# A change to a kernel

A Trainium2 kernel in raw Bass. Each change is traced through the code before it is run; then its result is given, and at the end why.

## The inputs

From the reference program:

~~~python
kernel_name = 'mk_perceiver_d1_seqx_r2_6ea839'
~~~

The reference program's inputs, by name, type and shape:

~~~text
x: float32 [1, 512, 512]
ctx_1024: float32 [1, 8192, 512]
L0_xattn_Wq: float32 [512, 512]
L0_xattn_Wk: float32 [512, 512]
L0_xattn_Wv: float32 [512, 512]
L0_xattn_gru_wi: float32 [1536, 512]
L0_xattn_gru_wh: float32 [1536, 512]
L0_xattn_gru_bi: float32 [1536]
L0_xattn_gru_bh: float32 [1536]
L0_xattn_slot_norm_w: float32 [512]
L0_xattn_input_norm_w: float32 [512]
L0_attn_w_qkv: float32 [1536, 512]
L0_attn_w_out: float32 [512, 512]
L0_attn_q_norm_w: float32 [32]
L0_attn_k_norm_w: float32 [32]
L0_ffn_proj_w: float32 [6, 512]
L0_ffn_anchors: float32 [6, 6]
L0_ffn_routing_temp: float32 []
L0_ffn_w1: float32 [6, 512, 256]
L0_ffn_w2: float32 [6, 256, 512]
~~~

## The kernel

This version passes the check below. Parts that the changes do not touch are left out, as marked.

~~~python
from contextlib import ExitStack
import numpy as np
import concourse.bass as bass
from concourse import mybir
F32 = mybir.dt.float32
F16 = mybir.dt.float16
BF16 = mybir.dt.bfloat16
ALU = mybir.AluOpType
ACT = mybir.ActivationFunctionType
AX = mybir.AxisListType
P = 128
D = 512
C = D // P
K = 512
TT = K // P
# ... lines 16 to 19 left out
ITERS = 3
H = 16
HD = D // H
HG = H // 4
# ... lines 24 to 29 left out
SCALE = float(D) ** -0.5
# ... lines 31 to 36 left out
QK_UNITS = C
# ... lines 38 to 54 left out
S_MAX = 2.0 ** 14
# ... lines 56 to 65 left out
def slot_kernel(nc, x, ctx, wq, wk, wv, wi_t, wh_u, win_b, small, half, wqkv_t, wout_t, w1_t, w2,
                proj_t, out):
    stack = ExitStack()
    with stack:
        def sb(name, shape, dt=F32):
            return stack.enter_context(nc.sbuf_tensor(name, shape, dt))
        def sem(name):
            return stack.enter_context(nc.semaphore(name))
        pt_dram = nc.dram_tensor("pt_scratch", (NT, P, 2 * C * P), F16, kind="Internal").ap()
        wu_dram = nc.dram_tensor("weight_units", (UNITS, P, 2 * C * P), F16, kind="Internal").ap()
        pn = sb("pn", [P, NT * 2 * D], F16)
        pt = sb("pt", [P, RING, 2, C, P], F16)
        cx = sb("cx", [P, RING, D])
        wr = sb("wr", [P, WRING, 2, C, P], F16)
        h32 = sb("h32", [P, C, K])
        hs = sb("hs", [P, 2, C, K], F16)
# ... lines 82 to 91 left out
        st = sb("st", [P, 128])
# ... lines 93 to 96 left out
        def pn_tile(t, part):
            return pn[:, bass.ds(t * (2 * D) + part * D, D)]
        def pn_w(t, part, c):
            return pn[:, bass.ds(t * (2 * D) + part * D + c * P, P)]
# ... lines 101 to 103 left out
        base = NT * D
        GU = C * P
# ... lines 106 to 113 left out
        wiT = take(C * 3 * D).rearrange("p (c e) -> p c e", c=C)
        wv_s = take(C * D).rearrange("p (c e) -> p c e", c=C)
        wq_s = take(C * D).rearrange("p (c e) -> p c e", c=C)
        wk_s = take(C * D).rearrange("p (c e) -> p c e", c=C)
        wqk = take(C * D).rearrange("p (c e) -> p c e", c=C)
        winb = take(D)
        x_s = take(TT * D).rearrange("p (t d) -> p t d", t=TT)
        assert base >= 4 * D
# ... lines 122 to 125 left out
        att_t = region(0, 4 * GU).bitcast(F16).rearrange("p (g i a t) -> p g i a t", g=HG, i=TT, a=2)
        att16 = region(4 * GU, 4 * GU).bitcast(F16).rearrange("p (g i a d) -> p g i a d", g=HG, i=TT, a=2)
        att32 = [region((8 + n) * GU, GU).rearrange("p (i d) -> p i d", i=TT) for n in range(2)]
        TAIL_W = TAIL_UNITS * GU
        vals = [region(TAIL_W + i * TT * D, TT * D).rearrange("p (t d) -> p t d", t=TT) for i in range(6)]
        x1, xn, xnT, q_n, k_n, v_n = vals
        assert TAIL_W + 6 * TT * D <= NT * D
# ... lines 133 to 135 left out
        ka = region(TAIL_W + 3 * TT * D, 2 * TT * D).bitcast(F16).rearrange("p (h t) -> p h t", t=K)
        hs_flat, qu_flat = (b[:, :, :, :].rearrange("p a c k -> p (a c k)") for b in (hs, qu))
        h32_flat = h32[:, :, :].rearrange("p c k -> p (c k)")
        ea_flat = ea[:, :, :].rearrange("p a k -> p (a k)")
        v_high = region(TAIL_W + 5 * TT * D, TT * H * VW // 2).bitcast(F16).rearrange("p (t h d) -> p t h d", t=TT, h=H)
        v_low16 = hs_flat[:, 0:TT * D].rearrange("p (t h d) -> p t h d", t=TT, h=H)
        e32 = (region(TAIL_W + 2 * TT * D, PCOLS), qu_flat.bitcast(F32)[:, 0:PCOLS])
# ... lines 143 to 145 left out
        qk3 = [ea_flat[:, n * 768:(n + 1) * 768].bitcast(F16).rearrange("p (h a d) -> p h a d", h=H, a=3) for n in range(2)]
        rope_t = wr[:, :, :, :, :].bitcast(F32).rearrange("p s a c k -> p (s a c k)")[:, 0:7 * D].rearrange("p (s d) -> p s d", s=7)
        banks = stack.enter_context(nc.psum_tensor("banks", [P, 8 * 512], F32))
        ps_all = banks[:, :]
        ps = [ps_all[:, i * 512:(i + 1) * 512] for i in range(8)]
# ... lines 151 to 159 left out
        vec = sem("vec_step")
# ... lines 161 to 197 left out
        x1_in = sem("x1_in")
        y_set, out_stored = sem("y_set"), sem("out_stored")
        back_turned, xn_set, xn_turned = (sem(n) for n in ("back_turned", "xn_set", "xn_turned"))
        PASSES = ((0, 3, 0), (3, 6, 1), (6, 9, 2), (9, 10, 3))
        def tail_src(k, g, j):
# ... lines 203 to 205 left out
            return w[j * P:(j + 1) * P, bass.ds((g - first) * D, D)] if k < 3 else w[j * P:(j + 1) * P, :]
        TAIL_SET = 6
# ... lines 208 to 212 left out
        s_mm, s_max, m_set, m_turned, m_kept = (
            sem(n) for n in ("s_mm", "s_max", "m_set", "m_turned", "m_kept"))
        st_mm, e_set, p_high, p_low_first, pv_mm, att_set, att_high, att_low = (
            sem(n) for n in ("st_mm", "e_set", "p_high", "p_low_first", "pv_mm", "att_set", "att_high", "att_low"))
        att_in = [sem(f"att_in{g}") for g in range(HG)]
# ... lines 218 to 221 left out
        qk3_high, qk3_low, qk_turned, qk_kept = (sem(n) for n in ("qk3_high", "qk3_low", "qk_turned", "qk_kept"))
        v_high_set, v_low_set, tail_set = (sem(n) for n in ("v_high_set", "v_low_set", "tail_set"))
        o_mm = sem("o_mm")
        z_mm, router_exps, l_sub, w_set, w_turned, wT_kept = (
            sem(n) for n in ("z_mm", "router_exps", "l_sub", "w_set", "w_turned", "wT_kept"))
        h_mm, h_act, wb_mm, hw_set, y_mm = (sem(n) for n in ("h_mm", "h_act", "wb_mm", "hw_set", "y_mm"))
        LEAD_T = 3
        LEAD_S = RING
        pickers_set = sem("pickers_set")
        xh_high, xh_low = sem("xh_high"), sem("xh_low")
# ... lines 232 to 237 stand in the diff
        slot_stats = diag[:, 0, 0:2 * TT * 6].rearrange("p (i k s) -> p i k s", i=TT, k=2)
        rb16 = rb[0:W3, 0:K // 2].bitcast(F16)
# ... lines 240 to 245 stand in the diff
        H_BANK = [(ps[4], ps[5], ps[1], ps[2])[q] if q < 4 else ps[4 + q % 2] for q in range(12)]
        O_BANK = (ps[4], ps[5], ps[6], ps[3])
        T_BANK = (ps[4:8], (ps[0], ps[1], ps[2], ps[7]))
        GELU = (ea[:, 0], ea[:, 1], qu_flat.bitcast(F32)[:, 0:K], qu_flat.bitcast(F32)[:, K:2 * K])
        S_BANK = ps[4:7]
        ST_BANK = ps[0:3]
        PV_BANK = (ps[3], ps[7])
        def qk_halves(n, half):
            i = n % TT
# ... lines 255 to 276 left out
        def _(sp):
# ... lines 278 to 285 left out
            for gt in range(3):
                if gt == 2:
                    sp.dma_start(x_s, x[0].rearrange("(t p) d -> p t d", p=P)).then_inc(x_in, 16)
                e = slice(gt * D, (gt + 1) * D)
# ... lines 290 to 293 left out
            def load_ctx(g, j):
                sp.dma_start(cx[:, j, :], ctx_v[:, bass.ds((g * RING + j) * D, D)]).then_inc(cx_in[j], 16)
# ... lines 296 to 309 left out
            def turn_tile(g, j):
# ... lines 311 to 315 left out
                sp.dma_start_transpose(pt[:, j].rearrange("p a c e -> p (a c) e"), pn[:, bass.ds((g * RING + j) * (2 * D), 2 * D)])                    .then_inc(pt_in[j], 16)
# ... lines 317 to 350 left out
            for w in range(2):
                sp.dma_start(aw[:, w * HD:(w + 1) * HD],
# ... lines 353 to 368 left out
            load_units(2, 0, QK_UNITS)
            sp.wait_ge(cx_sq, NT + TAIL_UNITS)
            tiles(sp, lambda g, j: load_pt(2, g, j), 0, 1)
            for first, last, k in PASSES:
                def load_split(g, j):
                    load_pt(2, g, j)
                    sp.wait_ge(part_low, NT + g * RING + j - (2 * RING - 1))
                    sp.dma_start(cx[:, j, :], tail_src(k, g - 1, j)).then_inc(cx_in[j], 16)
                tiles(sp, load_split, first + 1, last + 1)
# ... lines 378 to 384 stand in the diff
                sp.wait_ge(y_set, i + 1)
                sp.dma_start(out[0, i * P:(i + 1) * P, :], x1[:, i]).then_inc(out_stored, 16)
            sp.wait_ge(out_stored, 16 * TT)
        @block.gpsimd
        def _(pool):
            pool.memset(ones[:, :], 1.0).then_inc(ones_set, 1)
            pool.memset(st[:, 0:1], -0.5).then_inc(ones_set, 1)
            pool.memset(st[:, 1:2], EPS / S_X ** 2).then_inc(ones_set, 1)
            pool.memset(st[:, 2:3], EPS).then_inc(ones_set, 1)
            pool.memset(aw[:, 80:84], 0.0).then_inc(ones_set, 1)
# ... lines 395 to 401 left out
            def iteration(it, first):
# ... lines 403 to 406 left out
                def row_scale(g, j):
                    pool.wait_ge(cx_sq, g * RING + j + 1)
                    pool.tensor_tensor(st[:, 44 + j:45 + j], st[:, 40 + j:41 + j], st[:, 1:2], ALU.add).then_inc(cx_ms, 1)
# ... lines 410 to 423 left out
                if it == 1:
                    for first_g, last_g, k in PASSES:
                        def add_square(g, j):
# ... lines 427 to 429 left out
                            pool.tensor_tensor(aw[:, 80 + k:81 + k], aw[:, 80 + k:81 + k], aw[:, 84 + j:85 + j], ALU.add)\
# ... lines 431 to 433 left out
                    power(aw[:, 88:92], aw[:, 92:96], 4, pool_pow)
# ... lines 435 to 441 left out
            pool.dma_start(x1, x[0].rearrange("(t p) d -> p t d", p=P)).then_inc(x1_in, 16)
# ... lines 443 to 445 left out
            power(aw[:, 65:66], aw[:, 66:67], 1, aw_pow)
            pool.wait_ge(aw_pow, 1)
            for n in range(4):
                pool.memset(ka[96:P, 4 * n:4 * n + 4], S_MAX).then_inc(tail_set, 1)
            pool.wait_ge(tail_set, 4)
            pool.memset(v_high[:, :, :, HD:HD + 1], 1.0).then_inc(tail_set, 1)
            pool.memset(junk[:, :], 0.0).then_inc(tail_set, 1)
            pool.wait_ge(tail_set, TAIL_SET)
# ... lines 454 to 458 left out
            def head_add(n):
                pool.wait_ge(qk_raw, n + 1)
                rot = rope_t[:, n % 2]
                pool.tensor_tensor(rot, rot, rope_t[:, SWAP[n % 2]], ALU.add).then_inc(qk_rot, 1)
            def head_scale(n):
# ... lines 464 to 466 left out
                rot = rope_t[:, n % 2].rearrange("p (h d) -> p h d", h=H)
                pool.tensor_tensor(rot, rot, rope_t[:, 5, o + 32:o + 32 + H].unsqueeze(2).to_broadcast([P, H, HD]), ALU.mult)\
                    .then_inc(qk_set, 1)
            def head_low(n):
# ... lines 471 to 473 left out
                pool.tensor_tensor(qk3[n % 2][:, :, at], rope_t[:, n % 2].rearrange("p (h d) -> p h d", h=H),
                                   qk3[n % 2][:, :, 0], ALU.subtract).then_inc(qk3_low, 1)
            for n in range(2 * TT):
                if n == 0:
                    head_add(0)
                head_scale(n)
                if n + 1 < 2 * TT:
                    head_add(n + 1)
                head_low(n)
            def low_p(h):
                a, b = P_SPAN[1]
                pool.wait_ge(e_set, 2 * h + 2)
                pool.wait_ge(p_high, 2 * h + 2)
# ... lines 487 to 494 stand in the diff
            def split_high(dst, src, scale, done):
                act.activation(dst, src, ACT.Copy, scale=scale).then_inc(done, 1)
            def square_slots(c):
                act.activation(slot_squares[c], h32[:, c], ACT.Square).then_inc(slot_sq, 1)
            act.wait_ge(consts_in, 64)
            act.wait_ge(wqk_kept, C)
            act.activation(ea[:, :, :], wqk, ACT.Square, accum_out=st[:, 20:21]).then_inc(wqk_sq, 1)
            def put_slots():
                for c in range(C):
# ... lines 504 to 506 left out
                    split_high(hs[:, 0, c], h32[:, c], S_X, slots_high)
# ... lines 508 to 540 left out
            def iteration(it, first):
# ... lines 542 to 548 left out
                def square_unit(g, j):
# ... lines 550 to 552 left out
                    act.activation(junk[:, :], cx[:, j, :], ACT.Square, accum_out=aw[:, 84 + j:85 + j]).then_inc(cx_sq, 1)
                def unit_half(g, j):
# ... lines 555 to 557 left out
                    act.activation(pn_tile(n, 0), cx[:, j, :], ACT.Copy, scale=aw[:, 92 + k:93 + k]).then_inc(part_high, 1)
                def square(g, j):
                    act.wait_ge(cx_in[j], 16 * g + 16)
                    act.activation(junk[:, :], cx[:, j, :], ACT.Square, scale=D ** -0.5 / S_X, accum_out=st[:, 40 + j:41 + j]).then_inc(cx_sq, 1)
# ... lines 562 to 611 left out
                def high_slots(c):
                    split_high(hs[:, 0, c], h32[:, c], S_X, slots_high)
# ... lines 614 to 649 left out
            def head_high(n):
# ... lines 651 to 653 left out
                src = rope_t[:, n % 2].rearrange("p (h d) -> p h d", h=H).unsqueeze(2).to_broadcast([P, H, 2, HD])
                to = qk3[n % 2][:, :, 0:3:2] if n < TT else qk3[n % 2][:, :, 0:2]
                act.activation(to, src, ACT.Copy).then_inc(qk3_high, 1)
            def keep_qk(n):
                act.wait_ge(qk_turned, n + 1)
                act.activation(*qk_halves(n, 1), ACT.Copy).then_inc(qk_kept_up, 1)
            act.wait_ge(aw_step, 3)
            head_squares(0)
            for n in range(2 * TT):
                act.wait_ge(head_sum, n + 1)
                if n >= 2:
                    act.wait_ge(head_r, n - 1)
                o = (n % 2) * 64
                act.activation(rope_t[:, 5, o + 16:o + 16 + H], rope_t[:, 5, o:o + H], ACT.Sqrt, scale=1 / HD,
                               bias=st[:, 78:79]).then_inc(head_rms, 1)
                if n + 1 < 2 * TT:
                    head_squares(n + 1)
# ... lines 671 to 683 stand in the diff
                act.wait_ge(st_mm, 2 * h + g + 1)
                if h >= 2:
                    act.wait_ge((p_low_first, p_low_rest)[g], h - 1)
                act.activation(e32[h % 2][:, a:b], src, ACT.Exp, bias=aw[:, 68:69], scale=aw[:, 67:68]).then_inc(e_set, 1)
                if h >= 2:
                    act.wait_ge(pv_mm, h - 1)
                act.activation(p_hi[h % 2][:, a:b], src, ACT.Exp, bias=aw[:, 68:69], scale=aw[:, 67:68]).then_inc(p_high, 1)
            def att_halves(g):
                act.wait_ge(att_set, 4 * (g + 1))
                act.activation(att16[:, g, :, 0], att32[g % 2], ACT.Copy).then_inc(att_high, 1)
            for h in range(H):
# ... lines 695 to 698 left out
            att_halves(HG - 1)
# ... lines 700 to 728 left out
        def _(dve):
            count = [0]
            def step(ins):
                count[0] += 1
                ins.then_inc(vec, 1)
                dve.wait_ge(vec, count[0])
            def split_low(dst, src, scale, high, done):
                dve.scalar_tensor_tensor(dst, src, scale, high, ALU.mult, ALU.subtract).then_inc(done, 1)
            def post(ins):
                count[0] += 1
                ins.then_inc(vec, 1)
            def layer_norm(src, dst, done):
                for i in range(TT):
                    post(dve.bn_stats(st[:, 96 + 6 * i:102 + 6 * i], src[:, i]))
                dve.wait_ge(vec, count[0])
                for i in range(TT):
                    post(dve.bn_aggr(st[:, 120 + 2 * i:122 + 2 * i], st[:, 96 + 6 * i:102 + 6 * i]))
                dve.wait_ge(vec, count[0])
                dve.tensor_scalar(st[:, 8:12], st[:, 121:128:2], LN_EPS, None, ALU.add).then_inc(ln_stats, 1)
                dve.wait_ge(pool_pow, 1)
                for i in range(TT):
                    dve.tensor_scalar(dst[:, i], src[:, i], st[:, 120 + 2 * i:121 + 2 * i], st[:, 12 + i:13 + i],
                                      ALU.subtract, ALU.mult).then_inc(done, 1)
            def layer_norm_by_tile(src, dst, powers, done, tile_stats, follow):
                def norm(i):
                    dve.wait_ge(pool_pow, powers + i + 1)
                    dve.tensor_scalar(dst[:, i], src[:, i], st[:, 120 + 2 * i:121 + 2 * i], st[:, 12 + i:13 + i],
                                      ALU.subtract, ALU.mult).then_inc(done, 1)
                for i in range(TT):
                    tile_stats(i)
                    dve.tensor_scalar(st[:, 8 + i:9 + i], st[:, 121 + 2 * i:122 + 2 * i], LN_EPS, None, ALU.add)\
# ... lines 760 to 775 left out
            step(dve.tensor_tensor(gb[:, 0:8], sm[:, BI:BI + 8], sm[:, BH:BH + 8], ALU.add))
            step(dve.tensor_scalar(gb[:, 0:8], gb[:, 0:8], 0.5, None, ALU.mult))
            step(dve.tensor_scalar(gb[:, 8:12], sm[:, BH + 8:BH + 12], 0.5, None, ALU.mult))
            for c in range(C):
                dve.wait_ge(slots_high, c + 1)
                split_low(hs[:, 1, c], h32[:, c], S_X, hs[:, 0, c], slots_low)
            dve.wait_ge(norm_sum, 1)
            dve.tensor_scalar(st[:, 16:17], ps[0][:, 0:1], S_W ** -2, TINY, ALU.mult, ALU.add).then_inc(norm_in, 1)
# ... lines 784 to 791 left out
            def add_squares(b):
                sq = slot_squares
                dve.wait_ge(slot_sq, (C - 1) * (b + 1))
                dve.tensor_tensor(sq[0], sq[0], sq[1], ALU.add).then_inc(slot_sq_sum, 1)
                dve.wait_ge(slot_sq_sum, 4 * b + 1)
                dve.tensor_tensor(sq[0], sq[0], sq[2], ALU.add).then_inc(slot_sq_sum, 1)
            def add_last_square(b):
# ... lines 799 to 801 left out
                dve.tensor_tensor(sq[0], sq[0], sq[C - 1], ALU.add).then_inc(slot_sq_sum, 1)
# ... lines 803 to 818 left out
            def tail_tables():
                dve.wait_ge(consts_in, 96)
                dve.tensor_tensor(aw[:, 0:HD], aw[:, 0:HD], aw[:, HD:2 * HD], ALU.mult).then_inc(aw_step, 1)
                dve.wait_ge(aw_step, 1)
                step(dve.tensor_tensor(aw[:, HD:2 * HD], aw[:, 0:HD], aw[:, 0:HD], ALU.mult))
                step(dve.reduce_sum(aw[:, 64:65], aw[:, HD:2 * HD], AX.X))
                dve.tensor_scalar(aw[:, 65:66], aw[:, 64:65], S_QK ** -2, TINY, ALU.mult, ALU.add).then_inc(aw_step, 1)
                cos_t = sm[:, COS:COS + TT * HD].rearrange("p (t d) -> p t d", t=TT)
                sin_t = sm[:, SIN:SIN + TT * HD].rearrange("p (t d) -> p t d", t=TT)
                post(dve.tensor_scalar(tab[:, 2], cos_t, S_QK, None, ALU.mult))
                post(dve.tensor_scalar(tab[:, 3], sin_t, S_QK, None, ALU.mult))
                dve.wait_ge(aw_pow, 1)
                step(dve.tensor_scalar(aw[:, 0:HD], aw[:, 0:HD], aw[:, 66:67], None, ALU.mult))
                w_row = aw[:, 0:HD].unsqueeze(1).to_broadcast([P, TT, HD])
                post(dve.tensor_tensor(tab[:, 0], cos_t, w_row, ALU.mult))
                post(dve.tensor_tensor(tab[:, 1], sin_t, w_row, ALU.mult))
                post(dve.memset(aw[:, 68:69], S_P_LN))
                step(dve.reciprocal(aw[:, 69:70], aw[:, 66:67]))
                dve.tensor_scalar(aw[:, 67:68], aw[:, 69:70], ATT_SCALE / S_QK, None, ALU.mult).then_inc(vec, 1)
                count[0] += 1
                step(dve.reciprocal(aw[:, 72:76], aw[:, 92:96]))
                step(dve.tensor_scalar(st[:, 76:77], aw[:, 92:93], S_X, None, ALU.mult))
                step(dve.reciprocal(st[:, 77:78], st[:, 76:77]))
                step(dve.tensor_scalar(aw[:, 70:71], st[:, 77:78], aw[:, 75:76], 1 / S_V, ALU.mult, ALU.mult))
                step(dve.tensor_scalar(st[:, 4:5], aw[:, 73:74], 1 / S_X, None, ALU.mult))
                step(dve.tensor_scalar(st[:, 5:6], aw[:, 93:94], 1 / (32 * S_R), None, ALU.mult))
                step(dve.tensor_scalar(st[:, 6:7], aw[:, 73:74], aw[:, 74:75], 32.0, ALU.mult, ALU.mult))
                dve.tensor_scalar(st[:, 78:79], st[:, 76:77], st[:, 76:77], EPS, ALU.mult, ALU.mult).then_inc(aw_step, 1)
            def iteration(it, first):
                final = it == ITERS - 1
# ... lines 849 to 861 left out
                dve.tensor_scalar(st[:, 32:36], RED[:, 0:TT], 1 / D, EPS, ALU.mult, ALU.add).then_inc(sum_in, 1)
# ... lines 863 to 866 left out
                def query_low(f):
                    dve.wait_ge(move_high, 2 * C * it + f + 1)
                    dve.tensor_tensor(qu[:, 1, f], ea[:, f], qu[:, 0, f], ALU.subtract).then_inc(move_low, 1)
                if first:
                    dve.wait_ge(norm_sum, 2)
                    dve.tensor_scalar(st[:, 17:18], ps[3][:, 0:1], S_W ** -2, TINY, ALU.mult, ALU.add).then_inc(norm_in, 1)
# ... lines 873 to 887 left out
                def weights(g, j):
# ... lines 889 to 894 left out
                    dve.scalar_tensor_tensor(ah[:, b, 1], ea[:, b], st[:, 92 + b:93 + b], ah[:, b, 0], ALU.mult, ALU.subtract)\
                        .then_inc(attn_low, 1)
                    dve.wait_ge(acc_done, T + it + 2)
                    dve.scalar_tensor_tensor(acc[:, :], ea[:, b], st[:, 92 + b:93 + b], acc[:, :], ALU.mult, ALU.add)\
# ... lines 899 to 921 left out
                else:
                    def unit_low(g, j):
                        n = (g - 1) * RING + j
                        dve.wait_ge(part_high, NT + n + 1)
                        split_low(pn_tile(n, 1), cx[:, j], aw[:, 92 + k:93 + k], pn_tile(n, 0), part_low)
# ... lines 927 to 930 left out
                    if it == 1:
                        tiles(dve, plain, 0, NG - 1)
                        for j in range(RING):
                            plain(NG - 1, j)
                            if j == 1:
                                dve.wait_ge(norm_sum, 3)
                                dve.tensor_scalar(aw[:, 88:92], ps[6][:, 0:4], S_W ** -2, TINY, ALU.mult, ALU.add)\
# ... lines 938 to 945 left out
                dve.tensor_scalar(st[:, 32:36], RED[:, 0:TT], EPS * S_A, None, ALU.add).then_inc(gate_step, 1)
# ... lines 947 to 950 left out
                def update_low(c):
                    dve.wait_ge(move_high, 2 * C * it + C + c + 1)
                    dve.tensor_tensor(qu[:, 1, c], ea[:, c], qu[:, 0, c], ALU.subtract).then_inc(move_low, 1)
                for c in range(C):
                    dve.tensor_tensor(ea[:, c], U[c][:, :], rb[:, :], ALU.mult).then_inc(move_kept, 1)
                    if c >= 1:
                        update_low(c - 1)
                update_low(C - 1)
                if final:
                    tail_tables()
                def low_slots(c):
                    dve.wait_ge(slots_high, C * (it + 1) + c + 1)
                    split_low(hs[:, 1, c], h32[:, c], S_X, hs[:, 0, c], slots_low)
                for a in range(C):
# ... lines 965 to 970 stand in the diff
                    dve.wait_ge(gate_step, GATE_STEPS * it + 4 * a + 3)
                    dve.scalar_tensor_tensor(ea[:, 2], ea[:, 0], 1.0, ea[:, 2], ALU.add, ALU.mult).then_inc(gate_step, 1)
                    dve.wait_ge(gate_step, GATE_STEPS * it + 4 * a + 4)
# ... lines 974 to 987 stand in the diff
                        low_slots(2)
                        add_squares(it + 1)
                    dve.wait_ge(tanh_n, n + 1)
                    dve.tensor_tensor(ea[:, 2], h32[:, a], ea[:, 3], ALU.subtract).then_inc(gate_step, 1)
                    dve.wait_ge(gate_step, GATE_STEPS * it + 4 * a + 5)
                    dve.wait_ge(tanh_z, n + 1)
                    dve.scalar_tensor_tensor(ea[:, 2], ea[:, 1], 1.0, ea[:, 2], ALU.add, ALU.mult).then_inc(gate_step, 1)
                    dve.wait_ge(gate_step, GATE_STEPS * it + 4 * a + 6)
                    dve.scalar_tensor_tensor(h32[:, a], ea[:, 2], 0.5, ea[:, 3], ALU.mult, ALU.add).then_inc(h_new, 1)
                if not final:
# ... lines 998 to 1001 left out
            def slot_tile_stats(i):
                dve.wait_ge(back_turned, TT + i + 1)
                step(dve.tensor_tensor(x1[:, i, D - P:D], x1[:, i, D - P:D], ps[4 + i][:, D - P:D], ALU.add))
                step(dve.bn_stats(slot_stats[:, i, 1], x1[:, i, D - P:D]))
                step(dve.bn_aggr(st[:, 120 + 2 * i:122 + 2 * i], slot_stats[:, i]))
# ... lines 1007 to 1010 left out
            layer_norm_by_tile(x1, xn, 4, xn_set, slot_tile_stats, lambda i: low_x(0, i))
            def rotate(n):
                i, w = n % TT, n // TT
                src = ps[n % 4][:, :]
                cos = tab[:, 2 * w, i].unsqueeze(1).to_broadcast([P, H, HD])
                sn = tab[:, 2 * w + 1, i].rearrange("p (s d) -> p s d", s=2)
                sh = src.rearrange("p (h s d) -> p h s d", h=H, s=2)
                sw = rope_t[:, SWAP[n % 2]].rearrange("p (h s d) -> p h s d", h=H, s=2)
# ... lines 1019 to 1021 left out
                dve.tensor_tensor(rot.rearrange("p (h d) -> p h d", h=H), src.rearrange("p (h d) -> p h d", h=H),
                                  cos, ALU.mult)
                for s in range(2):
                    ins = dve.tensor_tensor(sw[:, :, s], sh[:, :, 1 - s], sn[:, s].unsqueeze(1).to_broadcast([P, H, HD // 2]),
                                            ALU.mult)
                ins.then_inc(qk_raw, 1)
            def head_norm(n):
                dve.wait_ge(rope_sq, n + 1)
                dve.reduce_sum(rope_t[:, 5, (n % 2) * 64:(n % 2) * 64 + H],
                               rope_t[:, 3 + n % 2].rearrange("p (h d) -> p h d", h=H), AX.X).then_inc(head_sum, 1)
            def keep_qk(n):
                dve.wait_ge(qk_turned, n + 1)
                dve.tensor_copy(*qk_halves(n, 0)).then_inc(qk_kept, 1)
            def low_v(i):
                dve.wait_ge(v_high_set, i + 1)
                dve.scalar_tensor_tensor(v_low16[:, i], ps[i][:, :].rearrange("p (h d) -> p h d", h=H), S_V,
                                         v_high[:, i, :, 0:HD], ALU.mult, ALU.subtract).then_inc(v_low_set, 1)
            for n in range(2 * TT):
                head_norm(n)
                rotate(n)
                if n >= 3:
                    keep_qk(n - 3)
# ... lines 1044 to 1063 stand in the diff
            def low_p(h):
                a, b = P_SPAN[0]
                dve.wait_ge(e_set, 2 * h + 1)
                dve.wait_ge(p_high, 2 * h + 1)
                if h >= 2:
                    dve.wait_ge(pv_mm, h - 1)
                dve.tensor_tensor(p_lo[h % 2][:, a:b], e32[h % 2][:, a:b], p_hi[h % 2][:, a:b], ALU.subtract).then_inc(p_low_first, 1)
            def normal(pair):
                src = PV_BANK[pair % 2][:, 0:8 * VW].rearrange("p (h i d) -> p h i d", h=2, i=TT)
                r = aw[:, 104 + 8 * (pair % 2):112 + 8 * (pair % 2)]
                dve.wait_ge(pv_mm, 2 * pair + 2)
                step(dve.reciprocal(r.rearrange("p (h i) -> p h i", h=2), src[:, :, :, HD]))
                for k in range(2):
                    at = (2 * (pair % 2) + k) * HD
                    dve.tensor_tensor(att32[pair // 2 % 2][:, :, at:at + HD], src[:, k, :, 0:HD],
# ... lines 1079 to 1094 stand in the diff
                low_p(h)
# ... lines 1096 to 1108 stand in the diff
                dve.wait_ge(o_mm, i + 1)
                step(dve.scalar_tensor_tensor(x1[:, i], O_BANK[i][:, :], aw[:, 70:71], x1[:, i], ALU.mult, ALU.add))
                step(dve.bn_stats(st[:, 96 + 6 * i:102 + 6 * i], x1[:, i]))
                step(dve.bn_aggr(st[:, 120 + 2 * i:122 + 2 * i], st[:, 96 + 6 * i:102 + 6 * i]))
            layer_norm_by_tile(x1, xn, 8, xn_set, attention_tile_stats, lambda i: low_x(1, i))
            step(dve.reduce_sum(st[0:W3, 32:32 + NE], ident[0:W3, 0:W3].rearrange("p (k e) -> p e k", e=NE), AX.X))
            dve.tensor_copy(pick, st[0:W3, 32:32 + NE].unsqueeze(2).to_broadcast([W3, NE, P])).then_inc(pickers_set, 1)
            q_r = rope_t[:, 0, 0:TT * NE].rearrange("p (t d) -> p t d", t=TT)
            prod = rope_t[:, 1, 0:TT * NE * NE].rearrange("p (t e d) -> p t e d", t=TT, e=NE)
            logit = rope_t[:, 2, 0:TT * NE]
# ... lines 1119 to 1133 left out
            step(dve.tensor_scalar(logit, logit, -6.0, st[:, 54:55], ALU.add, ALU.mult))
# ... lines 1135 to 1138 left out
            step(dve.tensor_tensor(gt_, gt_, eq_, ALU.add))
# ... lines 1140 to 1142 left out
            dve.tensor_tensor(shifted.rearrange("p (t e) -> p t e", t=TT), lg, top.unsqueeze(2).to_broadcast([P, TT, NE]),
                              ALU.subtract).then_inc(l_sub, 1)
# ... lines 1145 to 1152 left out
            step(dve.tensor_tensor(w_rest, wt, w3[:, :, 0:NE], ALU.subtract))
            step(dve.tensor_copy(w3[:, :, NE:2 * NE], w_rest))
            dve.tensor_tensor(w3[:, :, 2 * NE:W3], w_rest, w3[:, :, NE:2 * NE], ALU.subtract).then_inc(w_set, 1)
# ... lines 1156 to 1165 left out
            for q in range(12):
# ... lines 1167 to 1169 left out
                dve.tensor_tensor(hwh[:, 1, q], HW32[(q + 1) % 2], hwh[:, 0, q], ALU.subtract).then_inc(hw_low, 1)
            for i in range(TT):
                dve.wait_ge(y_mm, i + 1)
                dve.scalar_tensor_tensor(x1[:, i], ps[i][:, :], st[:, 6:7], x1[:, i], ALU.mult, ALU.add).then_inc(y_set, 1)
        @block.tensor
        def _(pe):
# ... lines 1176 to 1179 left out
            def busy(n, bank):
                for _ in range(n):
                    mm(bank[:, :], zeros16, tail_w[:, W2, 0])
# ... lines 1183 to 1192 left out
            def gate_product(n):
# ... lines 1194 to 1196 left out
                for k in range(C):
                    ins = mm(ps[4 + n % 4][:, :], wv_s[:, k, c * P:(c + 1) * P], wiT[:, k, gt * D:(gt + 1) * D], k == 0, k == C - 1)
# ... lines 1199 to 1217 left out
            def iteration(it, first):
                def unit_part(u, bank, move, starts, stops, chunks=range(C), ready=None):
                    if 0 in chunks:
                        pe.wait_ge(unit_in[u % WRING], it * (16 * (UNITS // WRING)) + 16 * (u // WRING + 1))
                    for c in chunks:
                        if ready is not None:
                            ready(c)
                        for pi, (a, b) in enumerate(PARTS3):
                            ins = mm(bank[:, :], wr[:, u % WRING, a, c, :], move[:, b, c, :],
                                     starts and c == 0 and pi == 0, stops and c == C - 1 and pi == 2)
                    if C - 1 in chunks:
                        ins.then_inc(unit_used, 1)
# ... lines 1230 to 1239 left out
                if first:
                    for f in range(C):
# ... lines 1242 to 1245 left out
                        unit_part(f, QB[f], hs, True, True, range(C), slots_ready if f == 0 else None)
# ... lines 1247 to 1254 left out
                else:
                    pe.wait_ge(h_new, C * it - 1)
                    for f in range(C):
# ... lines 1258 to 1261 left out
                        unit_part(f, QB[f], hs, True, False, range(C - 1), slots_ready if f == 0 else None)
                    slots_ready(C - 1)
                    for f in range(C):
                        if f == 2:
                            broadcast(0)
                        unit_part(f, QB[f], hs, False, True, range(C - 1, C))
# ... lines 1268 to 1304 left out
                if it == 1:
                    pe.wait_ge(cx_ms, NT + TAIL_UNITS)
                    mm(ps[6][:, 0:4], ones[:, :], aw[:, 80:84]).then_inc(norm_sum, 1)
                for j in range(RING):
                    if j == RING - 1:
                        if it == 1:
                            pe.wait_ge(norm_in, 3)
                        unit_part(QK_UNITS, GB(0)[0], hs, True, False)
# ... lines 1313 to 1320 left out
                for a in range(C):
                    B = GB(a)
                    u0 = QK_UNITS + 6 * a
                    n = C * it + a
                    if a >= 2:
                        pe.wait_ge(h_new, n - 1)
                    if a > 0:
                        unit_part(u0, B[0], hs, True, False)
                    else:
                        pe.wait_ge(exped, (it + 1) * NT)
                    unit_part(u0 + 1, B[1], hs, True, False, range(C // 2))
# ... lines 1332 to 1344 stand in the diff
                    unit_part(u0 + 4, B[3], qu, True, True)
                    unit_part(u0 + 5, B[1], qu, False, True)
            iterations(pe, iteration)
            pe.wait_ge(h_new, C * ITERS)
            for i in range(TT):
                turn(ps[4 + i][:, (C - 1) * P:D], h32[:, C - 1, i * P:(i + 1) * P]).then_inc(back_turned, 1)
            def turn_xn(n, i):
                pe.wait_ge(xn_set, TT * n + i + 1)
                for c in range(C):
# ... lines 1354 to 1366 left out
                if C - 1 in chunks:
                    ins.then_inc(qkv_mm, 1)
            def turn_qk(n):
                pe.wait_ge(qk3_high, n + 1)
                pe.wait_ge(qk3_low, n + 1)
                if n >= 2:
                    pe.wait_ge(qk_kept, n - 1)
                    pe.wait_ge(qk_kept_up, n - 1)
                for h in range(H):
# ... lines 1376 to 1382 stand in the diff
            qkv(0)
            turn_xn(0, 2)
            turn_xn(0, 3)
            for n in range(1, 3 * TT - 1):
                qkv(n)
                if n >= 3:
                    turn_qk(n - 3)
            qkv(3 * TT - 1, range(C // 2))
            pe.wait_ge(qk_kept, 2 * TT)
# ... lines 1392 to 1394 left out
            pe.wait_ge(tail_set, TAIL_SET)
            def s_product(h, k):
# ... lines 1397 to 1399 left out
                if h >= 1:
                    pe.wait_ge(s_max, 4 * (h - 1) + (1, 3, 3, 4)[k])
# ... lines 1402 to 1406 left out
            def turn_m(h):
                pe.wait_ge(m_set, h + 1)
                for i in range(TT):
                    ins = pe.transpose(S_BANK[2][96:P, :].bitcast(F16)[:, K + i * P:K + (i + 1) * P], qm[:, h % 4, i], ident16,
                                       tile_position=(0, 96))
                ins.then_inc(m_turned, 1)
            def st_product(h):
                pe.wait_ge(m_kept, h + 1)
                for g, blocks in enumerate(P_BLOCKS):
                    if h >= 1:
                        pe.wait_ge(p_high, 2 * (h - 1) + g + 1)
                    for b in blocks:
                        o = ps_all[:, P_AT[b]:P_AT[b] + K - b * P]
                        mm(o, ka[:, h, b * P:(b + 1) * P], qa_rows(h, slice(0, P))[:, b * P:K], True, False, skip_group_check=True)
# ... lines 1421 to 1426 stand in the diff
                if pair >= 2 and h % 2 == 0:
                    pe.wait_ge(att_set, 2 * (pair - 1))
                for i in range(TT):
                    o = PV_BANK[pair % 2][:, ((h % 2) * TT + i) * VW:((h % 2) * TT + i) * VW + HD + 1]
                    for b in range(i + 1):
                        at = P_AT[b] + (i - b) * P
                        hi, lo = p_hi[h % 2][:, at:at + P], p_lo[h % 2][:, at:at + P]
                        mm(o, hi, v_high[:, b, h, 0:HD + 1], b == 0, False, skip_group_check=True)
                        mm(o[:, 0:HD], hi, v_low16[:, b, h], False, False, skip_group_check=True)
# ... lines 1436 to 1440 left out
            turn_m(0)
            for k in range(4):
                s_product(1, k)
            def attention_out(g):
                pe.wait_ge(att_in[g], 16)
                for i in range(TT):
                    for pi, (a, b) in enumerate(PARTS3):
                        ins = mm(O_BANK[i][:, :], att_t[:, g, i, a], tail_w[:, WOUT + g, b], g == 0 and pi == 0,
                                 g == HG - 1 and pi == 2, skip_group_check=True)
                    if g == HG - 1:
# ... lines 1451 to 1464 stand in the diff
                    s_product(h + 2, 3)
            pe.wait_ge(att_set, H - 2)
            attention_out(0)
            pv(H - 1)
            for g in range(1, HG):
                attention_out(g)
            def router(i):
                pe.wait_ge(x32_set, i + 1)
                for c in range(C):
# ... lines 1474 to 1483 stand in the diff
                for c in range(C):
                    for pi, (a, b) in enumerate(PARTS3):
                        ins = mm(H_BANK[q][:, :], tail_w[:, W1 + 4 * (q // 4) + c, a, (q % 4) * P:(q % 4 + 1) * P], xh[1][:, b, c, :],
                                 c == 0 and pi == 0, c == C - 1 and pi == 2)
                ins.then_inc(h_mm, 1)
            def weight_rows(e):
                if e >= 2:
                    pe.wait_ge(hw_set, 2 * (e - 1))
                mm(ps[6 + e % 2][:, :], pick[:, e], rb16).then_inc(wb_mm, 1)
            def expert_out(q):
                pe.wait_ge(hw_low, q + 1)
                for i in range(TT):
                    for pi, (a, b) in enumerate(PARTS3):
                        ins = mm(ps[i][:, :], hwh[:, b, q, i * P:(i + 1) * P], tail_w[:, W2 + q, a], q == 0 and pi == 0,
                                 q == 11 and pi == 2)
                    if q == 11:
# ... lines 1500 to 1505 stand in the diff
            pe.wait_ge(w_set, 1)
            for i in range(TT):
                ins = pe.transpose(ps[6][0:W3, :].bitcast(F16)[:, i * P:(i + 1) * P], w3[:, i], ident16)
            ins.then_inc(w_turned, 1)
            hidden(3)
            pe.wait_ge(wT_kept, 1)
            pe.wait_ge(pickers_set, 2)
            weight_rows(0)
            weight_rows(1)
# ... lines 1515 to 1524 left out
def layouts(x, ctx_1024, L0_xattn_Wq, L0_xattn_Wk, L0_xattn_Wv, L0_xattn_gru_wi, L0_xattn_gru_wh,
# ... lines 1526 to 1542 left out
        rows(L0_ffn_anchors), lower, cos, sin, np.eye(P, dtype=np.float32)], axis=1)
    wh_u = f(L0_xattn_gru_wh).reshape(3, C, P, C, P).transpose(4, 1, 0, 3, 2)
    return {
# ... lines 1546 to 1549 left out
        "w1_t": f(L0_ffn_w1).transpose(1, 0, 2).reshape(D, NE * DE), "w2": f(L0_ffn_w2).reshape(NE * DE, D),
        "proj_t": f(L0_ffn_proj_w).reshape(NE, C, P).transpose(2, 1, 0).reshape(P, C * NE),
    }
def kernel(**inputs):
# ... lines 1554 to 1562 left out
    args.append(nc.dram_tensor("out_0", (1, K, D), F32, kind="ExternalOutput").ap())
# ... lines 1564 to 1566 left out
~~~

## The check

Each version is built for the chip and then run in the instruction-level simulator with its race detector on. The run must end, and the outputs must be finite and agree with the reference within bounds. A version can fail by a data race, a semaphore race, a deadlock, NaN or inf, wrong values, a read of memory that it has not written, or a refusal by the build. The simulator fills memory that was never written with NaN and refuses most reads of bytes that still belong to an earlier tile.

## Change 1, to the kernel above

~~~diff
--- before.py
+++ after.py
@@ -232,6 +232,7 @@
         x32_set, hw_high, hw_low = sem("x32_set"), sem("hw_high"), sem("hw_low")
         head_sum = sem("head_sum")
         mask_set = sem("mask_set")
+        m_step, last_att_low = sem("m_step"), sem("last_att_low")
         junk = sb("junk", [P, D], F16)
         aw = sb("aw", [P, 128])
         qm = junk[:, :].rearrange("p (s i d) -> p s i d", s=4, i=TT)
@@ -240,6 +241,7 @@
         w3 = acc[:, 0:TT * W3 // 2].bitcast(F16).rearrange("p (t e) -> p t e", t=TT)
         tab = rb[:, :].rearrange("p (w t d) -> p w t d", w=4, t=TT)
         gb = sb("gb", [P, 3 * C])
+        qm32 = st[:, 32:40].rearrange("p (s i) -> p s i", s=2)
         qk_rot = sem("qk_rot")
         def GB(a):
             return (ps[6], ps[4], ps[5], ps[7]) if a % 2 == 0 else ps[0:4]
@@ -378,7 +380,10 @@
             tiles(sp, lambda g, j: load_pt(2, g, j), PASSES[-1][1] + 1)
             load_units(2, QK_UNITS, UNITS)
             for g in range(HG):
-                sp.wait_ge(att_low, g + 1)
+                if g < HG - 1:
+                    sp.wait_ge(att_low, g + 1)
+                else:
+                    sp.wait_ge(last_att_low, 1)
                 sp.dma_start_transpose(att_t[:, g].rearrange("p i a t -> p (i a) t"),
                                        att16[:, g].rearrange("p i a d -> p (i a d)")).then_inc(att_in[g], 16)
             for i in range(TT):
@@ -487,8 +492,25 @@
                 if h >= 2:
                     pool.wait_ge(pv_mm, h - 1)
                 pool.tensor_tensor(p_lo[h % 2][:, a:b], e32[h % 2][:, a:b], p_hi[h % 2][:, a:b], ALU.subtract).then_inc(p_low_rest, 1)
+            def set_m(h):
+                nm = aw[:, 96 + 4 * (h % 2):100 + 4 * (h % 2)]
+                pool.wait_ge(s_max, 4 * h + 4)
+                pool.tensor_scalar(qm32[:, h % 2], nm, 1 / S_MAX, None, ALU.mult).then_inc(m_step, 1)
+                pool.wait_ge(m_step, 2 * h + 1)
+                pool.tensor_copy(qm[:, h % 4, :, 0], qm32[:, h % 2]).then_inc(m_step, 1)
+                pool.wait_ge(m_step, 2 * h + 2)
+                pool.tensor_tensor(qm[:, h % 4, :, 1], qm32[:, h % 2], qm[:, h % 4, :, 0], ALU.subtract).then_inc(m_set, 1)
+            def att_rest(g):
+                pool.wait_ge(att_high, g + 1)
+                pool.tensor_tensor(att16[:, g, :, 1], att32[g % 2], att16[:, g, :, 0], ALU.subtract).then_inc(att_low, 1)
+            set_m(0)
+            set_m(1)
             for h in range(H):
+                if h + 2 < H:
+                    set_m(h + 2)
                 low_p(h)
+                if h >= 7 and h % 4 == 3:
+                    att_rest((h - 7) // 4)
             row_powers(1 + TT)
         @block.scalar
         def _(act):
@@ -671,13 +693,15 @@
                 if n >= 3:
                     keep_qk(n - 3)
                 head_high(n)
-            for n in range(2 * TT - 3, 2 * TT):
-                keep_qk(n)
-            act.wait_ge(tail_set, TAIL_SET)
-            for i in range(TT):
+            def high_v(i):
                 act.wait_ge(qkv_mm, 2 * TT + i + 1)
                 act.activation(v_high[:, i, :, 0:HD], ps[i][:, :].rearrange("p (h d) -> p h d", h=H), ACT.Copy,
                                scale=S_V).then_inc(v_high_set, 1)
+            act.wait_ge(tail_set, TAIL_SET)
+            for n in range(2 * TT - 3, 2 * TT):
+                high_v(n - 2 * TT + 3)
+                keep_qk(n)
+            high_v(TT - 1)
             def exps(h, g):
                 a, b = P_SPAN[g]
                 src = ps_all[:, a:b]
@@ -965,6 +989,14 @@
                     n = C * it + a
                     A = GB(a)
                     unit = it * UNITS + QK_UNITS + 6 * a
+                    if a == C - 1 and final:
+                        dve.wait_ge(x1_in, 16)
+                        for i in range(TT):
+                            dve.wait_ge(back_turned, i + 1)
+                            post(dve.tensor_tensor(x1[:, i, 0:D - P], x1[:, i, 0:D - P], ps[4 + i][:, 0:D - P], ALU.add))
+                        dve.wait_ge(vec, count[0])
+                        for i in range(TT):
+                            post(dve.bn_stats(slot_stats[:, i, 0], x1[:, i, 0:D - P]))
                     dve.wait_ge(unit_used, unit + 3)
                     dve.wait_ge(tanh_r, n + 1)
                     dve.tensor_scalar(ea[:, 2], A[2][:, :], st[:, 27:28], gb[:, 8 + a:9 + a], ALU.mult, ALU.add).then_inc(gate_step, 1)
@@ -974,14 +1006,6 @@
                     if a == C - 1 and not final:
                         low_slots(0)
                         low_slots(1)
-                    if a == C - 1 and final:
-                        dve.wait_ge(x1_in, 16)
-                        for i in range(TT):
-                            dve.wait_ge(back_turned, i + 1)
-                            post(dve.tensor_tensor(x1[:, i, 0:D - P], x1[:, i, 0:D - P], ps[4 + i][:, 0:D - P], ALU.add))
-                        dve.wait_ge(vec, count[0])
-                        for i in range(TT):
-                            post(dve.bn_stats(slot_stats[:, i, 0], x1[:, i, 0:D - P]))
                     dve.wait_ge(unit_used, unit + 5)
                     dve.scalar_tensor_tensor(ea[:, 2], A[3][:, :], st[:, 29:30], ea[:, 2], ALU.mult, ALU.add).then_inc(n_in_set, 1)
                     if a == C - 1 and not final:
@@ -1044,20 +1068,18 @@
                 o = (n % 2) * 64
                 dve.wait_ge(head_rms, n + 1)
                 dve.reciprocal(rope_t[:, 5, o + 32:o + 32 + H], rope_t[:, 5, o + 16:o + 16 + H]).then_inc(head_r, 1)
+            dve.wait_ge(tail_set, TAIL_SET)
             for n in range(2 * TT - 3, 2 * TT):
+                low_v(n - 2 * TT + 3)
                 keep_qk(n)
             def s_maximum(h, k):
                 i = S_ROWS[k]
                 b, at = S_AT[i]
                 dve.wait_ge(s_mm, 4 * h + (1, 3, 3, 4)[k])
+                if h >= 2:
+                    dve.wait_ge(m_set, h - 1)
                 dve.tensor_reduce(aw[:, 96 + 4 * (h % 2) + i:97 + 4 * (h % 2) + i], S_BANK[b][:, at:at + (i + 1) * P], AX.X,
                                   ALU.max, negate=True).then_inc(s_max, 1)
-            def set_m(h):
-                nm = aw[:, 96 + 4 * (h % 2):100 + 4 * (h % 2)]
-                dve.wait_ge(s_max, 4 * h + 4)
-                step(dve.tensor_scalar(qm[:, h % 4, :, 0], nm, 1 / S_MAX, None, ALU.mult))
-                dve.scalar_tensor_tensor(qm[:, h % 4, :, 1], nm, 1 / S_MAX, qm[:, h % 4, :, 0], ALU.mult, ALU.subtract)\
-                    .then_inc(m_set, 1)
             def keep_m(h):
                 dve.wait_ge(m_turned, h + 1)
                 dve.tensor_copy(qa_rows(h, slice(96, P)), S_BANK[2][96:P, :].bitcast(F16)[:, K:2 * K]).then_inc(m_kept, 1)
@@ -1079,16 +1101,13 @@
                                       r[:, 4 * k:4 * k + 4].unsqueeze(2).to_broadcast([P, TT, HD]), ALU.mult).then_inc(att_set, 1)
             def att_rest(g):
                 dve.wait_ge(att_high, g + 1)
-                dve.tensor_tensor(att16[:, g, :, 1], att32[g % 2], att16[:, g, :, 0], ALU.subtract).then_inc(att_low, 1)
-            dve.wait_ge(tail_set, TAIL_SET)
+                dve.tensor_tensor(att16[:, g, :, 1], att32[g % 2], att16[:, g, :, 0], ALU.subtract).then_inc(last_att_low, 1)
             for h in range(2):
                 for k in range(4):
                     s_maximum(h, k)
-                set_m(h)
-                for i in range(2 * h, 2 * h + 2):
-                    low_v(i)
                 if h == 0:
                     keep_m(0)
+            low_v(TT - 1)
             for h in range(H):
                 if h + 1 < H:
                     keep_m(h + 1)
@@ -1096,13 +1115,10 @@
                 if h + 2 < H:
                     for k in range(4):
                         s_maximum(h + 2, k)
-                    set_m(h + 2)
                 if 3 <= h < H - 1 and h % 2 == 1:
                     normal((h - 3) // 2)
                 if h == H - 2:
                     normal(H // 2 - 2)
-                if h >= 7 and h % 4 == 3:
-                    att_rest((h - 7) // 4)
             normal(H // 2 - 1)
             att_rest(HG - 1)
             def attention_tile_stats(i):
@@ -1332,13 +1348,13 @@
                     if a == 0:
                         broadcast(1)
                     unit_part(u0 + 1, B[1], hs, True, False, range(C // 2, C))
-                    unit_part(u0 + 2, B[2], hs, True, True)
                     if it == ITERS - 1 and a == C - 1:
                         pe.wait_ge(h_new, C * ITERS - 1)
                         for i in range(TT):
                             for c in range(C - 1):
                                 ins = turn(ps[4 + i][:, c * P:(c + 1) * P], h32[:, c, i * P:(i + 1) * P])
                             ins.then_inc(back_turned, 1)
+                    unit_part(u0 + 2, B[2], hs, True, True)
                     unit_part(u0 + 3, B[0], qu, False, True, ready=updates_ready if a == 0 else None)
                     if a == 0:
                         pe.wait_ge(bc_kept, 2 * it + 2)
@@ -1376,7 +1392,7 @@
                     bank = ps[4 + 2 * (n % 2) + h // 8][0:96, :].bitcast(F16)
                     ins = pe.transpose(bank[:, (h % 8) * P:(h % 8 + 1) * P], qk3[n % 2][:, h].rearrange("p a d -> p (a d)"), ident16)
                 ins.then_inc(qk_turned, 1)
-            busy(12, ps[0])
+            busy(8, ps[0])
             turn_xn(0, 0)
             busy(3, ps[0])
             turn_xn(0, 1)
@@ -1421,6 +1437,9 @@
                         ins = mm(o[:, 0:P], maskb, identb, False, True, skip_group_check=True)
                     ins.then_inc(st_mm, 1)
             def pv(h):
+                if h == 0:
+                    pe.wait_ge(v_high_set, TT)
+                    pe.wait_ge(v_low_set, TT)
                 pe.wait_ge(p_low_first, h + 1)
                 pe.wait_ge(p_low_rest, h + 1)
                 pair = h // 2
@@ -1451,14 +1470,14 @@
                         ins.then_inc(o_mm, 1)
             for h in range(H):
                 if h == 0:
-                    pe.wait_ge(v_high_set, TT)
-                    pe.wait_ge(v_low_set, TT)
+                    pe.wait_ge(v_high_set, TT - 1)
+                    pe.wait_ge(v_low_set, TT - 1)
                 st_product(h)
-                if h + 1 < H:
-                    turn_m(h + 1)
                 if h + 2 < H:
                     for k in range(3):
                         s_product(h + 2, k)
+                if h + 1 < H:
+                    turn_m(h + 1)
                 if h >= 1:
                     pv(h - 1)
                 if h + 2 < H:
@@ -1474,10 +1493,10 @@
                     ins = mm(ps[6][:, i * NE:(i + 1) * NE], xnT[:, c, i * P:(i + 1) * P], pj[:, c * NE:(c + 1) * NE], c == 0, c == C - 1)
                 ins.then_inc(z_mm, 1)
             for i in range(TT):
-                busy((3, 5, 2, 2)[i], ps[7])
+                busy((3, 5, 5, 2)[i], ps[7])
                 turn_xn(1, i)
-                if i >= 1:
-                    router(i - 1)
+                if i >= 2:
+                    router(i - 2)
             def hidden(q):
                 if q >= 4:
                     pe.wait_ge(h_act, (q - 3) if q < 6 else q - 1)
@@ -1500,6 +1519,7 @@
                         ins.then_inc(y_mm, 1)
             pe.wait_ge(xh_low, 2 * TT)
             hidden(0)
+            router(TT - 2)
             router(TT - 1)
             hidden(1)
             hidden(2)
~~~

### Trace

1. Hunks in order.
- New semaphores `m_step`, `last_att_low`; new view `qm32 = st[:, 32:40]`.
- SP: the last attention transpose waits `last_att_low` instead of `att_low` 4.
- Pool: gains `set_m` (reads `aw[:, 96:104]`, writes `qm32`, `qm`) and `att_rest(0..2)`.
- ACT: `high_v(i)` is interleaved with the last `keep_qk`, after the `tail_set` wait.
- DVE: the final `x1` add and `bn_stats` block moves ahead of the r gate of a=3.
- DVE: `low_v` is interleaved with `keep_qk(5..7)`; `s_maximum` gains an `m_set` wait; `set_m` and three `att_rest` calls leave.
- PE: the h32 turns move ahead of unit u0+2; `busy` counts change; `v_*_set` waits split into TT-1 and TT; `turn_m(h+1)` goes after `s_product(h+2, 0..2)`; routers 2 and 3 go after `hidden(0)`.

2. `qm32` values. Pool computes nm/S_MAX into fp32, waits `m_step` 2h+1, copies to fp16, waits 2h+2, then subtracts the copy. Each `set_m` adds two to `m_step`: h=0 gives 1, 2; h=1 gives 3, 4; h=15 gives 31, 32. The counts match, and only Pool increments it. All operands are SBUF, so the Trainium skill's rule that GpSimd cannot reach PSUM is kept. The low half has the old sign: nm/S_MAX minus high.

3. Can `qm32[:, h%2]` be overwritten early? `set_m(h)` waits `s_max` 4h+4, and for h>=2 DVE issues those maxima only after `m_set` h-1, which is the end of `set_m(h-2)`. Closed. The same wait protects `aw[:, 96+4*(h%2)...]`: h=2 waits 1, h=9 waits 8, h=15 waits 14. `qm` slot h%4: `set_m(4)` needs `s_mm` 20, issued on PE after `turn_m(3)`, so `turn_m(0)` has finished; the TensorE page gives matmuls program-order completion.

4. Who else uses `st[:, 32:40]`? Printed writers are iteration sums in 32:36 and, after attention, `st[0:W3, 32:32 + NE]`. The later write follows `keep_m(15)`, which follows `m_set` 16. The earlier ones precede the tail. Other users of 36:40 are in left-out lines; `row_scale` starts at 40. `qm` lies in `junk`, whose memset Pool awaits through `tail_set` before `set_m(0)`.

5. Does the new three-engine loop turn? DVE: maxima(0), `keep_m(0)`, maxima(1), `low_v(3)`. Pool: `set_m(0)`, `set_m(1)`, then waits `s_max` 12. PE h=0: `st_product(0)`, `s_product(2,0..2)`, `turn_m(1)` on `m_set` 2, `s_product(2,3)`. DVE h=0: `keep_m(1)`, `low_p(0)`, maxima(2). Pool then runs `set_m(2)`, `low_p(0)`. PE h=1: `turn_m(2)` on `m_set` 3, then `pv(0)` on `p_low_rest` 1. Both come.
Middle, h=8: PE `turn_m(9)` needs `set_m(9)`, Pool trip 7; `pv(7)` needs Pool `low_p(7)`, same trip. `set_m(10)` needs `s_product(10,3)`, after `pv(7)`, and `low_p(7)` precedes `set_m(10)` on Pool. No cycle. Last, h=14: no `set_m`; `turn_m(15)` needs `set_m(15)` from Pool trip 13.

6. Does moving `turn_m(h+1)` disturb bank `ps[6]`? It writes partitions 96..127, fp32 columns 256..511. It waits `m_set` h+2, so every maximum of head h+1 has been read, and `st_product(h)` already waited `m_kept` h+1 for the previous copy. DVE reads maxima of h+2 only after `keep_m(h+1)`, hence after `turn_m(h+1)`.
Could an early `s_product(h+2, k<3)` wait for `m_kept` h+2, which would now be a deadlock? The body's lines are left out. Wait counts `(1, 3, 3, 4)` show k=1 and k=2 share a bank; k=0 and k=3 are alone. The split before and after `pv`, leaving k=3 last, fits k=3 being the one in `S_BANK[2]` beside M, and k=3 still follows `turn_m(h+1)`. Printed lines show no cycle; this remains a residual risk.

7. `att_rest` on Pool. Calls at h=7, 11, 15 give g=0, 1, 2; `att_low` reaches 1, 2, 3. SP waits 1, 2, 3, then `last_att_low` 1 from DVE's `att_rest(3)`. Matching. Splitting the semaphore avoids two engines incrementing one.
Does Pool's read of `att32[0]` race with DVE's `normal(4)`, which reuses it? `normal(4)` runs at h=11 after `pv_mm` 10; `pv(9)` needed `p_low_rest` 10, from Pool `low_p(9)`, issued after `att_rest(0)` at h=7. The TensorE page calls GpSimd a strict FIFO per Q7, and completion covers all eight cores, so the increment implies the read is over. The caution about one core reading another's partitions does not apply: both work partition for partition. For `att32[1]`, `normal(6)` waits `pv_mm` 14, needing `low_p(13)`, after `att_rest(1)` at h=11. `att32[0]` for g=2 has no later `normal`.
Can Pool stall at h=7 on `att_high`? `att_set` 4 comes from `normal(1)` at DVE h=5, before anything Pool still owes; `set_m(9)` and `low_p(7)` are already issued. Closed.

8. `high_v`/`low_v` order. PE: `qkv(8)`, `turn_qk(5)`, `qkv(9)`, `turn_qk(6)`, `qkv(10)`, `turn_qk(7)`, half of `qkv(11)`, then `qk_kept` 8. ACT waits `qkv_mm` 9, keep 5, 10, keep 6, 11, keep 7, matching that order; DVE does the same with `v_high_set` 1, 2, 3, which ACT's `high_v` raises. `high_v(3)` and `low_v(3)` follow keep 7, so no cycle. Banks `ps[0..2]` are read while PE writes other banks.
Memory: `v_low16` is the first half of `hs`, now written while `qkv(9..11)` may run. Do those products read `hs`? They read `xh[0]`, whose definition is left out. `xh[1]` must survive while GELU uses `ea` and `qu_flat`, and `xh` is an indexed pair; that `xh[0]` lies outside `hs` is a guess. No printed line shows a conflict. `v_high` lies in its own sixth of the tail region, and its ones are awaited through `tail_set`.

9. Split waits. `st_product(0)` writes `ps[0:3]`; TT-1 = 3 covers V tiles 0..2. `ps[3]` is first rewritten by `pv(0)`, which now waits TT for both. DVE's `low_v(3)` precedes its loop and depends only on `high_v(3)`, which precedes ACT's exponentials.

10. Final gate. At a=3 gate banks are `ps[0:4]`; turns write `ps[4..7]` after `h_new` 11, when all of GB(2) was consumed. DVE waits `back_turned` i+1 per bank, and PE needs nothing from a=3's DVE work before turning. Unit u0+2 still precedes `unit_used` unit+3. `x1_in` comes from Pool's DMA, with prior waits partly left out; nothing printed ties it to the a=3 gate. `post` counts and the following wait move together.

11. Router. `router(0)`, `router(1)` run at i=2, 3, later than before, so `ps[6]` is freer. Routers 2, 3 come after `hidden(0)`, which writes `ps[4]`, and before `hidden(2)`, which overwrites T bank `ps[1]`. `hidden(0)` waits `xh_low` 8, from the layer norm that precedes DVE's logits. The `busy` writes to `ps[7]` precede `turn_xn(1,3)`, and `normal(7)` has left that bank before `att_in[3]`.

12. Weighing. No fault follows from the printed lines. The riskiest new access is the earlier `low_v(0)` write into `hs`, resting on where `xh[0]` lies; next is the hidden wait inside `s_product`. Pool's new `att32` read is closed by `p_low_rest` through `pv_mm`, and `qm32` reuse by `dve.wait_ge(m_set, h - 1)`. The forecast is a pass.

Verdict before the run: it passes the check (chance of passing: 82 in 100).

### Result

The version passed the check. It also gave the right result on a Trainium2 chip.

## Why change 1 passed

A near version failed with a semaphore race:

~~~text
SemaphoreRace: DVE (I-5300) increments semaphore 210:att_low from 3 to 4 and is not ordered after SP (I-1206)'s wait for it >= 3, which can be met by Pool (I-1662) (incremented it to 3) and also by this update: on hardware the wait may pass after either.
~~~

From that version to this one:

~~~diff
--- before.py
+++ after.py
@@ -233,5 +233,5 @@
         head_sum = sem("head_sum")
         mask_set = sem("mask_set")
-        m_step = sem("m_step")
+        m_step, last_att_low = sem("m_step"), sem("last_att_low")
         junk = sb("junk", [P, D], F16)
         aw = sb("aw", [P, 128])
@@ -381,5 +381,8 @@
             load_units(2, QK_UNITS, UNITS)
             for g in range(HG):
-                sp.wait_ge(att_low, g + 1)
+                if g < HG - 1:
+                    sp.wait_ge(att_low, g + 1)
+                else:
+                    sp.wait_ge(last_att_low, 1)
                 sp.dma_start_transpose(att_t[:, g].rearrange("p i a t -> p (i a) t"),
                                        att16[:, g].rearrange("p i a d -> p (i a d)")).then_inc(att_in[g], 16)
@@ -1099,5 +1102,5 @@
             def att_rest(g):
                 dve.wait_ge(att_high, g + 1)
-                dve.tensor_tensor(att16[:, g, :, 1], att32[g % 2], att16[:, g, :, 0], ALU.subtract).then_inc(att_low, 1)
+                dve.tensor_tensor(att16[:, g, :, 1], att32[g % 2], att16[:, g, :, 0], ALU.subtract).then_inc(last_att_low, 1)
             for h in range(2):
                 for k in range(4):
~~~

The place that could most easily break is `att_low`. The change moves groups 0 to 2 of `att_rest` to Pool while group 3 stays on DVE, so two engines finish work that one SP loop waits for.

In the near version both incremented `att_low`. The message names the rule: DVE I-5300 raises it from 3 to 4 and is not ordered after SP I-1206's wait for 3, which Pool I-1662 can meet and DVE's update can too. Nothing printed makes DVE's `att_rest(3)` wait for SP to pass that wait, nor for Pool's third subtraction. DVE's increment could therefore stand in for Pool's, and SP could start transposing `att16[:, 2]` before Pool has written its low half.

Here DVE's increment goes to `last_att_low` and SP waits `last_att_low` 1 only for g=3. `att_low` then has Pool alone as producer, reaching 1, 2, 3 at h=7, 11, 15, and each semaphore has one producer.

Another new access is Pool's read of `att32[g % 2]`. It stays ahead of the next `normal` on that buffer, because `normal` waits `pv_mm`, and `pv` waits a `p_low_rest` that Pool issues after `att_rest`. This version passed in the simulator and was right on a Trainium2 chip.

The trace in hindsight. The forecast was right. Step 7 decided it: "Splitting the semaphore avoids two engines incrementing one", with the `att32` reuse closed through `p_low_rest` and `pv_mm`. It did not spell out that DVE could meet the wait for 3.

Step 10 left one dependence open: the moved block's `dve.wait_ge(x1_in, 16)` now precedes `dve.wait_ge(unit_used, unit + 3)`, so Pool's `x1` DMA must not itself wait for that a=3 gate. Its earlier waits are partly left out, and the pass shows that no such cycle exists.

Step 6 on `s_product`'s inner waits and step 8 on where `xh[0]` lies rested on left-out lines and a guess; step 11's `T_BANK` use is also partly unseen. The pass shows no deadlock and no reported race there, which settles those doubts for the check.

To carry over. When part of a producer's work moves to another engine, check that each semaphore count a consumer waits for can be reached only by the intended increments; give the second engine its own semaphore unless its increment is ordered after the earlier wait or after the increments that wait counts.
